# A change to a kernel

A Trainium2 kernel in raw Bass. Each change is traced through the code before it is run; then its result is given, and at the end why.

## The inputs

From the reference program:

~~~python
kernel_name = 'mk_vit_tower_d1_tok_img256_r4_719273'
~~~

The reference program's inputs, by name, type and shape:

~~~text
x: float32 [64, 1, 84, 84]
L0_tok_W: float32 [7, 64]
L0_tok_b: float32 [64]
L0_attn_Q: float32 [8, 32, 64]
L0_attn_K: float32 [8, 32, 64]
L0_attn_VO: float32 [8, 64, 64]
L0_ffn_gamma: float32 [64]
L0_ffn_beta: float32 [64]
L0_ffn_Wr: float32 [64, 8]
L0_ffn_br: float32 [8]
L0_ffn_W1: float32 [8, 64, 128]
L0_ffn_b1: float32 [8, 128]
L0_ffn_W2: float32 [8, 128, 64]
L0_ffn_b2: float32 [8, 64]
~~~

## The kernel

This version passes the check below. Parts that the changes do not touch are left out, as marked.

~~~python
import concourse.bass as bass
from concourse import mybir
from contextlib import ExitStack
F32 = mybir.dt.float32
F32R = mybir.dt.float32r
BF16 = mybir.dt.bfloat16
ALU = mybir.AluOpType
ACT = mybir.ActivationFunctionType
AX = mybir.AxisListType
IMGS, PX, T, D = 64, 84, 64, 64
GRID = 8
HEADS, R = 8, 32
EXPERTS, HID = 8, 128
HALVES, PAIRS = 2, 16
NPAIR = HALVES * PAIRS
GP = 4
GCOL = GP * 2 * T
NG = NPAIR // GP
TOK = IMGS * T
MAPS = 7
FROWS = 64
QCOL = 512
NQ = TOK // (2 * QCOL)
EPS = 1e-5
BIG = -3.0e38
MAGIC = 0x5F3759DF
I32 = mybir.dt.int32
BUSY = (0, 0, 0)
X_BANKS = (0, 1, 2, 3, 5, 6, 7, 5)
def vit_block(nc, x, tok_w, tok_b, wq, wk, wvo, gamma, beta, wr, br, w1, b1, w2, b2,
              ops_c, square_c, pick_c, out):
    ctx = ExitStack()
    with ctx:
        def sb(name, shape, dt=F32):
            return ctx.enter_context(nc.sbuf_tensor(name, shape, dt))
        def sem(name):
            return ctx.enter_context(nc.semaphore(name))
        early = sb("early", [128, IMGS * 2 * PX])
        img = early[0:PX // 2, :].rearrange("r (b s w) -> r b s w", b=IMGS, s=2)
        hid = early[:, 0:4 * QCOL].rearrange("p (b c) -> p b c", b=4)
# ... lines 41 to 77 left out
        gam = sb("gam", [128, 1])
        bet = sb("bet", [128, 1])
        q_s = sb("q_s", [R, HEADS, D])
        k_s = sb("k_s", [R, HEADS, 2, D])
        qk1 = sb("qk1", [128, HEADS * D], F32R)
        qk2 = sb("qk2", [128, HEADS * D], F32R)
        vo = sb("vo", [128, 4, D])
        sc = sb("sc", [128, 2, 512])
        ex = sb("ex", [128, 2, 512])
        pT = sb("pT", [128, 2, 512])
        vv = sb("vv", [128, 2, 2, 4, D])
        mx = sb("mx", [128, 2, HEADS])
        sm = sb("sm", [128, 2, HEADS])
        rs = sb("rs", [128, 2, HEADS])
        oT = sb("oT", [128, NPAIR * T])
        w1_s = sb("w1_s", [128, EXPERTS * HID])
        w1a = sb("w1a", [128, EXPERTS * HID], F32R)
        w1b = sb("w1b", [128, EXPERTS * HID], F32R)
        b1_s = sb("b1_s", [HID, EXPERTS])
        b1f = sb("b1f", [HID, EXPERTS])
        w2_s = sb("w2_s", [HID, EXPERTS, D])
        b2_s = sb("b2_s", [24, D])
        b2r = sb("b2r", [24, D])
        b2p = sb("b2p", [24, 3, D], BF16)
        wr_s = sb("wr_s", [128, EXPERTS])
        wrab = sb("wrab", [128, 2 * EXPERTS], F32R)
        br_s = sb("br_s", [128, EXPERTS])
# ... lines 105 to 119 left out
        banks = ctx.enter_context(nc.psum_tensor("banks", [128, 8, 512], F32))
        ps = [banks[:, b, :] for b in range(8)]
        VPB, TB, OB, SIDE = ps[4], ps[5], ps[6], ps[7]
        YB = ps[6]
        ld_x = [sem(f"ld_x{c}") for c in range(4)]
        ld_row, ld_con, ld_tok, ld_att, ld_ffn, ld_ffp = (sem(n) for n in ("ld_row", "ld_con", "ld_tok", "ld_att", "ld_ffn", "ld_ffp"))
        busy_sb = sem("busy_sb")
        zeroed, consts, wtok_sb, wprep, bias_mm, bias_sb = (sem(n) for n in ("zeroed", "consts", "wtok_sb", "wprep", "bias_mm", "bias_sb"))
        t0_mm, t0_act, t0_dve, t1_mm, t1_act, t1_dve = (sem(n) for n in ("t0_mm", "t0_act", "t0_dve", "t1_mm", "t1_act", "t1_dve"))
        ft_mm, ft_sb, mean_mm, h_mm, h_sb = (sem(n) for n in ("ft_mm", "ft_sb", "mean_mm", "h_mm", "h_sb"))
        qk_mm, qk_half, qk_sb = sem("qk_mm"), sem("qk_half"), sem("qk_sb")
        dve_step = sem("dve_step")
        centred, squared, normed, part1, part2 = (sem(n) for n in ("centred", "squared", "normed", "part1", "part2"))
        xt_mm, xt_act, xt_dve = sem("xt_mm"), sem("xt_act"), sem("xt_dve")
# ... lines 134 to 137 left out
        side_mm, side_free = sem("side_mm"), sem("side_free")
        join_mm, join_sb, mean_sb, lg_sb, pool_step = (sem(n) for n in ("join_mm", "join_sb", "mean_sb", "lg_sb", "pool_step"))
        rstd_sb, gates_mm, gates_sb = sem("rstd_sb"), sem("gates_mm"), sem("gates_sb")
        lead_v, lead_t, gate_sp = sem("lead_v"), sem("lead_t"), sem("gate_sp")
# ... lines 142 to 144 left out
        def halfs(t, f):
            return t[:, 2 * f:2 * f + 2].rearrange("p k a j e -> p (k a j) e")
        def centre(engine, f):
            c = slice(16 * f, 16 * f + 16)
            return engine.tensor_tensor(halfs(xc, f), halfs(h, f), mean[:, c].unsqueeze(2).to_broadcast([128, 16, D]), ALU.subtract)
        def apply(engine, f):
            c = slice(16 * f, 16 * f + 16)
            return engine.tensor_tensor(halfs(sq, f), halfs(xc, f), rstd[:, c].unsqueeze(2).to_broadcast([128, 16, D]), ALU.mult)
        def second_part(engine, f):
            c = slice(16 * f, 16 * f + 16)
            return engine.tensor_tensor(x12[:, c, 1, :], halfs(sq, f), x12[:, c, 0, :], ALU.subtract)
        def gates(engine, link, f):
            up = lambda ap: ap.unsqueeze(2).to_broadcast([128, 16, EXPERTS])
            engine.wait_ge(lead_t, f + 1)
            engine.tensor_scalar(g1[:, :], lead[:, 1, :], 0.5, 0.5, ALU.mult, ALU.add)
            link(engine.tensor_scalar(g2[:, :], lead[:, 1, :], -0.5, 0.5, ALU.mult, ALU.add))
            engine.tensor_tensor(oh1[:, :, :], oh1[:, :, :], up(g1[:, :]), ALU.mult)
            link(engine.tensor_tensor(oh2[:, :, :], oh2[:, :, :], up(g2[:, :]), ALU.mult))
            link(engine.tensor_tensor(oh1[:, :, :], oh1[:, :, :], oh2[:, :, :], ALU.add))
            link(engine.tensor_copy(gp[:, :, 0, :], oh1[:, :, :]))
            link(engine.tensor_tensor(oh2[:, :, :], oh1[:, :, :], gp[:, :, 0, :], ALU.subtract))
            link(engine.tensor_copy(gp[:, :, 1, :], oh2[:, :, :]))
            engine.tensor_tensor(gp[:, :, 2, :], oh2[:, :, :], gp[:, :, 1, :], ALU.subtract).then_inc(gate_sp, 1)
        def attention(slot, side):
            with slot.engine.Fori(0, NG // 4) as i:
                for q in range(2):
                    for p in range(GP):
                        slot(i * 2 + q, q, p, i * (2 * GP) + (q * GP + p), 2)
            for g in range(NG // 2, NG):
                for p in range(GP):
                    slot(g, g % 2, p, g * GP + p, min(2, NG - 1 - g))
                    side(0, (g - NG // 2) * GP + p)
        def feed_forward(step, side, before_loop=lambda: None):
            for k in range(NQ // 2):
                step(k, lambda n: side(1, 8 * k + n))
            before_loop()
            with step.engine.Fori(NQ // 2, NQ) as k:
                step(k, lambda n: None)
        def on(engine):
            def mark(f):
                f.engine = engine
                return f
            return mark
        @block.sync
        def _(sp):
            xv = x.rearrange("b c (r s) w -> r (b c) (s w)", s=2)
            for c in range(4):
                for f in range(HALVES):
                    b = 32 * f + 8 * c
                    sp.dma_start(img[:, b:b + 8, :, :].rearrange("r b s w -> r b (s w)"), xv[:, b:b + 8, :]).then_inc(ld_x[c], 16)
            sp.dma_start(w1_s[0:D, :].rearrange("d (n k) -> d n k", k=HID), w1.rearrange("n d k -> d n k")).then_inc(ld_ffn, 16)
            sp.dma_start(w1_s[D:128, :].rearrange("d (n k) -> d n k", k=HID), w1.rearrange("n d k -> d n k")).then_inc(ld_ffn, 16)
            sp.dma_start(w2_s[:, :, :], w2.rearrange("n k d -> k n d")).then_inc(ld_ffn, 16)
            sp.dma_start(pick_f[:, :, :], pick_c).then_inc(ld_ffn, 16)
            ov = out.rearrange("(f m a) (i q j) e -> f q a m i (j e)", f=HALVES, a=2, i=GRID, q=2)
            for k in range(NQ):
# ... lines 201 to 205 left out
        def _(pool):
            pool.memset(wrep[:, :], 0.0).then_inc(zeroed, 1)
            pool.wait_ge(zeroed, 1)
            for f in range(HALVES):
                pool.dma_start(wrep[64 * f:64 * f + MAPS * GRID, :], tok_w.unsqueeze(1).to_broadcast([MAPS, GRID, D])).then_inc(ld_tok, 16)
                pool.dma_start(wrep[64 * f + MAPS * GRID:64 * f + MAPS * GRID + 1, :], tok_b.rearrange("(a e) -> a e", a=1)).then_inc(ld_tok, 16)
            for f in range(2):
                c = slice(64 * f, 64 * f + 64)
                pool.dma_start(gam[c, :], gamma.rearrange("(e a) -> e a", a=1)).then_inc(ld_ffp, 16)
                pool.dma_start(bet[c, :], beta.rearrange("(e a) -> e a", a=1)).then_inc(ld_ffp, 16)
                pool.dma_start(wr_s[c, :], wr).then_inc(ld_ffp, 16)
            pool.dma_start(br_s[:, :], br.rearrange("(a e) -> a e", a=1).to_broadcast([128, EXPERTS])).then_inc(ld_ffp, 16)
            for c in range(3):
                pool.dma_start(b2_s[8 * c:8 * c + 8, :], b2).then_inc(ld_ffp, 16)
            with nc.allow_non_contiguous_dma(reason="4 KB of biases, hidden unit on partitions"):
                pool.dma_start(b1_s[:, :], b1.rearrange("n k -> k n")).then_inc(ld_ffp, 16)
            steps = [0]
            def link(ins):
                steps[0] += 1
                ins.then_inc(pool_step, 1)
                pool.wait_ge(pool_step, steps[0])
            pool.wait_ge(ld_ffn, 16 * 4)
            pool.tensor_copy(pick[:, :, :], pick_f[:, :, :]).then_inc(wprep, 1)
            pool.wait_ge(ld_ffp, 16 * 11)
            link(pool.tensor_copy(b2p[:, 0, :], b2_s[:, :]))
            link(pool.tensor_tensor(b2r[:, :], b2_s[:, :], b2p[:, 0, :], ALU.subtract))
            link(pool.tensor_copy(b2p[:, 1, :], b2r[:, :]))
            pool.tensor_tensor(b2p[:, 2, :], b2r[:, :], b2p[:, 1, :], ALU.subtract).then_inc(wprep, 1)
            pool.wait_ge(mean_sb, 1)
            pool.wait_ge(h_sb, 2)
            centre(pool, 1).then_inc(centred, 1)
            def norm(n, b):
                pool.wait_ge(r_done, n + 1)
                pool.tensor_tensor(
                    pn[:, b, :].rearrange("p (q o u) -> p o q u", o=2, u=T),
                    ex[:, b, :].rearrange("p (o q u) -> p o q u", o=2, u=T),
                    rs[:, b, :].rearrange("p (o q) -> p o q", o=2).unsqueeze(3).to_broadcast([128, 2, 4, T]),
                    ALU.mult).then_inc(p_norm, 1)
            norm(0, 0)
            @on(pool)
            def slot(g, gb, p, n, left):
                if p < GP - 1 or left >= 1:
                    norm(n + 1, (p + 1) % 2)
            attention(slot, lambda f, step: None)
            pool.wait_ge(mean_sb, 3)
            centre(pool, 1).then_inc(centred, 1)
            pool.wait_ge(rstd_sb, 1)
# ... lines 253 to 257 left out
        def _(act):
            act.dma_start(ops[:, :], ops_c).then_inc(ld_row, 16)
            act.dma_start(square[:, :], square_c).then_inc(ld_con, 16)
            act.dma_start(q_s[:, :, :], wq.rearrange("h r d -> r h d")).then_inc(ld_att, 16)
            for c in range(2):
                act.dma_start(k_s[:, :, c, :], wk.rearrange("h r d -> r h d")).then_inc(ld_att, 16)
            for o in range(2):
                act.dma_start(vo[64 * o:64 * o + 64, :, :], wvo.rearrange("(q o) d e -> o d q e", o=2)[o]).then_inc(ld_att, 16)
            for c in (1, 3):
                act.wait_ge(t0_mm, c + 1)
                act.activation(t0[:, 4 * c:4 * c + 4, :].rearrange("p m w -> p (m w)"), ps[c][:, 0:4 * PX], ACT.Copy).then_inc(t0_act, 1)
            for c in (1, 3):
                act.wait_ge(t1_mm, c + 1)
                act.activation(t1[:, :, 4 * c:4 * c + 4, :].rearrange("w r m i -> w m r i"),
                               ps[4 + c][0:PX, :].rearrange("w (m r i) -> w m r i", m=4, i=GRID), ACT.Copy).then_inc(t1_act, 1)
            act.wait_ge(qk_mm, 1)
            act.activation(qk1[:, :], ps[1][:, :], ACT.Copy, scale=1.0 / 8.0).then_inc(qk_half, 1)
            def residual(f):
                for a in range(2):
                    act.wait_ge(h_mm, 2 * f + a + 1)
                    if f == 0:
                        act.wait_ge(centred, a + 1)
                    act.activation(h[:, 2 * f:2 * f + 2, a, :, :], ps[2 + 2 * f + a][:, :].rearrange("p (q j e) -> p q j e", q=2, e=D),
                                   ACT.Copy).then_inc(h_sb, 1)
            def squares(f, count):
                act.wait_ge(centred, count)
                act.activation(halfs(sq, f), halfs(xc, f), ACT.Square).then_inc(squared, 1)
            def first_part(f, count):
                act.wait_ge(normed, count)
                act.activation(x12[:, 16 * f:16 * f + 16, 0, :].bitcast(F32R), halfs(sq, f), ACT.Copy).then_inc(part1, 1)
            def xt_out(c):
                act.wait_ge(xt_mm, c + 1)
                f, q, a = c // 4, (c // 2) % 2, c % 2
                act.activation(
                    xT[:, :].rearrange("p (f m a j i) -> p f a j m i", f=2, m=PAIRS, a=2, i=GRID)[:, f, a, 4 * q:4 * q + 4],
                    ps[X_BANKS[c]][:, :].rearrange("p (j m i) -> p j m i", j=4, i=GRID), ACT.Copy).then_inc(xt_act, 1)
            squares(0, 2)
            residual(1)
            residual(0)
            squares(1, 3)
            first_part(0, 1)
            xt_out(1)
            xt_out(3)
            def x_twice(g, gb):
                act.wait_ge(x_mm, g + 1)
                act.activation(xd[:, gb, :], SIDE[:, :], ACT.Copy).then_inc(x_sb, 1)
            def prep(k, gb, q, bank=VPB):
                act.wait_ge(prep_mm, k + 1)
                act.activation(gq[:, gb, q, :], bank[:, :], ACT.Copy).then_inc(prep_sb, 1)
            def exps(n, b):
                act.wait_ge(s_sub, n + 1)
                act.activation(ex[:, b, :], sc[:, b, :], ACT.Exp).then_inc(e_done, 1)
            def values(n, b):
                act.wait_ge(v_mm, n + 1)
                act.activation(vv[:, b].rearrange("p a q e -> p (a q e)"), VPB[:, :], ACT.Copy).then_inc(v_sb, 1)
            x_twice(0, 0)
            for k in range(6):
                if k == 3:
                    first_part(1, 2)
                prep(k, k // 4, k % 4, (VPB, ps[2])[k % 2])
            exps(0, 0)
            xt_out(5)
            xt_out(7)
            values(0, 0)
            exps(1, 1)
            @on(act)
            def slot(g, gb, p, n, left):
                act.wait_ge(t_mm, n + 1)
                act.activation(pT[:, p % 2, :], TB[:, :], ACT.Copy).then_inc(t_sb, 1)
                if p == 0 and left >= 1:
                    x_twice(g + 1, 1 - gb)
                if p < GP - 1 or left >= 1:
                    values(n + 1, (p + 1) % 2)
                if p < 2 and left >= 1:
                    prep(n + 6, 1 - gb, p + 2)
                if p >= 2 and left >= 2:
                    prep(n + 6, gb, p - 2)
                if p < 2 or left >= 1:
                    exps(n + 2, p % 2)
                if p == GP - 1:
                    act.wait_ge(o_mm, g + 1)
                    act.activation(
                        oT[:, :].rearrange("p (j c) -> p j c", j=GRID)[:, :, bass.ds(g * (GP * GRID), GP * GRID)].rearrange("p j (m i) -> p j m i", i=GRID),
                        OB[:, 0:GP * T].rearrange("p (m j i) -> p j m i", m=GP, j=GRID), ACT.Copy).then_inc(o_sb, 1)
            def input_out(f, c):
                act.wait_ge(side_mm, 6 * f + 1 + c)
                act.activation(xfT[:, f * 2048 + c * 512:f * 2048 + c * 512 + 512], SIDE[:, :], ACT.Copy).then_inc(side_free, 1)
            def lead_out(f):
                act.wait_ge(lead_v, f + 1)
                act.activation(lead[:, 1, :], lead[:, 0, :], ACT.Tanh, scale=0.5).then_inc(lead_t, 1)
            def gates_out(f):
                act.wait_ge(side_mm, 6 * f + 6)
                act.activation(gT[:, f * 2048:f * 2048 + 1024], SIDE[0:24, :].bitcast(BF16), ACT.Copy).then_inc(side_free, 1)
            def side(f, step):
                if step == (3, 1)[f]:
                    squares(f, 4 + f)
                if step == (6, 5)[f]:
                    first_part(f, 3 + f)
                first = (8, 7)[f]
                if first <= step < first + 4:
                    input_out(f, step - first)
                if step == 13:
                    lead_out(f)
            attention(slot, side)
            @on(act)
            def step(k, side):
                for n in range(EXPERTS):
                    for a in range(2):
                        b = 2 * (n % 2) + a
                        act.wait_ge(u_mm, k * 16 + (2 * n + a + 1))
                        act.activation(hid[:, b, :], ps[b][:, :], ACT.Gelu, bias=b1f[:, n:n + 1]).then_inc(hid_sb, 1)
                    side(n)
                act.wait_ge(y_mm, k * 8 + 8)
                act.activation(yT[:, :], YB[:, :], ACT.Copy).then_inc(y_sb, 1)
            gates_out(0)
            feed_forward(step, side, lambda: gates_out(1))
        @block.vector
        def _(dve):
            steps = [0]
            def link(ins):
                steps[0] += 1
                ins.then_inc(dve_step, 1)
                dve.wait_ge(dve_step, steps[0])
            def rsqrt(y, v, half_v, t, first, last):
                if first == 0:
                    dve.tensor_scalar(half_v, v, -0.5, None, ALU.mult)
                    link(dve.tensor_scalar(y.bitcast(I32), v.bitcast(I32), 1, None, ALU.logical_shift_right))
                    link(dve.tensor_scalar(y.bitcast(I32), y.bitcast(I32), -1.0, float(MAGIC), ALU.mult, ALU.add))
                for _ in range(first, last):
                    link(dve.tensor_tensor(t, y, y, ALU.mult))
                    link(dve.tensor_tensor(t, t, half_v, ALU.mult))
                    link(dve.scalar_tensor_tensor(y, t, 1.5, y, op0=ALU.add, op1=ALU.mult))
            def weights(part):
                if part == 0:
                    dve.wait_ge(ld_ffn, 16 * 4)
                    dve.wait_ge(ld_ffp, 16 * 11)
                    link(dve.tensor_scalar(w1a[:, :], w1_s[:, :], gam[:, :], None, ALU.mult))
                    dve.scalar_tensor_tensor(w1b[:, :], w1_s[:, :], gam[:, :], w1a[:, :].bitcast(F32),
                                             op0=ALU.mult, op1=ALU.subtract).then_inc(wprep, 1)
                    link(dve.tensor_scalar(wrab[:, 0:EXPERTS], wr_s[:, :], gam[:, :], None, ALU.mult))
                    dve.scalar_tensor_tensor(wrab[:, EXPERTS:2 * EXPERTS], wr_s[:, :], gam[:, :], wrab[:, 0:EXPERTS].bitcast(F32),
                                             op0=ALU.mult, op1=ALU.subtract).then_inc(wprep, 1)
                if part == 1:
                    dve.wait_ge(bias_mm, 1)
                    dve.tensor_tensor(b1f[:, :], b1_s[:, :], ps[7][:, 128:136], ALU.add).then_inc(bias_sb, 1)
                    dve.tensor_tensor(brf[:, :], br_s[:, :], ps[7][:, 136:144], ALU.add).then_inc(bias_sb, 1)
            dve.memset(busy[:, :], 1.0).then_inc(busy_sb, 1)
            dve.wait_ge(ld_con, 16)
            dve.tensor_copy(identb[:, :], ident[:, :]).then_inc(consts, 1)
            dve.tensor_copy(fold[:, :], fold_f[:, :]).then_inc(consts, 1)
            dve.wait_ge(ld_tok, 64)
            link(dve.reduce_sum(wavg[:, :], wrep[:, :], axis=AX.X))
            link(dve.tensor_scalar(wavg[:, :], wavg[:, :], 1.0 / D, None, ALU.mult))
            dve.tensor_scalar(wmean[:, :], mask[:, :], wavg[:, :], None, ALU.mult).then_inc(wtok_sb, 1)
            dve.tensor_tensor(wtok[:, :, :], wrep[:, :].unsqueeze(1).to_broadcast([128, GRID, D]),
                              mask[:, :].unsqueeze(2).to_broadcast([128, GRID, D]), ALU.mult).then_inc(wtok_sb, 1)
            for c in (0, 2):
                dve.wait_ge(t0_mm, c + 1)
                dve.tensor_copy(t0[:, 4 * c:4 * c + 4, :].rearrange("p m w -> p (m w)"), ps[c][:, 0:4 * PX]).then_inc(t0_dve, 1)
            for c in (0, 2):
                dve.wait_ge(t1_mm, c + 1)
                dve.tensor_copy(t1[:, :, 4 * c:4 * c + 4, :].rearrange("w r m i -> w m r i"),
                                ps[4 + c][0:PX, :].rearrange("w (m r i) -> w m r i", m=4, i=GRID)).then_inc(t1_dve, 1)
            dve.wait_ge(ft_mm, 1)
            dve.tensor_scalar(feat[:, :], ps[0][:, 0:256], one[:, :], None, ALU.add).then_inc(ft_sb, 1)
            dve.wait_ge(qk_half, 1)
            dve.scalar_tensor_tensor(qk2[:, :], ps[1][:, :], 1.0 / 8.0, qk1[:, :].bitcast(F32),
                                     op0=ALU.mult, op1=ALU.subtract).then_inc(qk_sb, 1)
            dve.wait_ge(mean_mm, 1)
            link(dve.tensor_copy(mean[:, :].rearrange("p (f q a j) -> p f q a j", f=2, q=2, a=2)[:, 0],
                                 ps[0][:, 0:16].rearrange("p (a q j) -> p q a j", a=2, q=2)))
            link(dve.tensor_copy(mean[:, :].rearrange("p (f q a j) -> p f q a j", f=2, q=2, a=2)[:, 1],
                                 ps[6][:, 0:16].rearrange("p (a q j) -> p q a j", a=2, q=2)))
            dve.sem_inc(mean_sb, 1)
            for a in range(2):
                    dve.wait_ge(h_mm, a + 1)
                    for q in range(2):
                        k = q
                        ins = dve.tensor_tensor(
                            xc[:, k, a, :, :], ps[2 + a][:, 256 * q:256 * q + 256].rearrange("p (j e) -> p j e", j=4),
                            mean[:, 8 * k + 4 * a:8 * k + 4 * a + 4].unsqueeze(2).to_broadcast([128, 4, D]), ALU.subtract)
                    ins.then_inc(centred, 1)
            def scale(f, count, one_eps, eps):
                c = slice(16 * f, 16 * f + 16)
                dve.wait_ge(squared, count)
                link(dve.reduce_sum(var[:, c], halfs(sq, f), axis=AX.X))
                link(dve.tensor_scalar(var[:, c], var[:, c], one_eps / D, eps, ALU.mult, ALU.add))
            def newton(f, first=0, last=3):
                c = slice(16 * f, 16 * f + 16)
                rsqrt(rstd[:, c], var[:, c], hvar[:, c], tmp[:, c], first, last)
            def xt_out(c):
                dve.wait_ge(xt_mm, c + 1)
                f, q, a = c // 4, (c // 2) % 2, c % 2
                dve.tensor_copy(
                    xT[:, :].rearrange("p (f m a j i) -> p f a j m i", f=2, m=PAIRS, a=2, i=GRID)[:, f, a, 4 * q:4 * q + 4],
                    ps[X_BANKS[c]][:, :].rearrange("p (j m i) -> p j m i", j=4, i=GRID)).then_inc(xt_dve, 1)
            scale(0, 1, 1.0, EPS)
            newton(0)
            apply(dve, 0).then_inc(normed, 1)
            scale(1, 2, 1.0, EPS)
            dve.wait_ge(part1, 1)
            second_part(dve, 0).then_inc(part2, 1)
            weights(1)
            xt_out(0)
            xt_out(2)
            newton(1)
            apply(dve, 1).then_inc(normed, 1)
            def less_max(n, b):
                dve.wait_ge(s_mm, n + 1)
                raw = banks[:, 2 * b:2 * b + 2, 0:256].rearrange("p o (q u) -> p o q u", u=T)
                peak = mx[:, b, :].rearrange("p (o q) -> p o q", o=2)
                dve.reduce_max(peak, raw, axis=AX.X).then_inc(mx_done, 1)
                dve.wait_ge(mx_done, n + 1)
                dve.tensor_tensor(sc[:, b, :].rearrange("p (o q u) -> p o q u", o=2, u=T), raw,
                                  peak.unsqueeze(3).to_broadcast([128, 2, 4, T]), ALU.subtract).then_inc(s_sub, 1)
            def sums(n, b):
                dve.wait_ge(e_done, n + 1)
                dve.reduce_sum(sm[:, b, :], ex[:, b, :].rearrange("p (h u) -> p h u", u=T), axis=AX.X).then_inc(sm_done, 1)
                dve.wait_ge(sm_done, n + 1)
                dve.reciprocal(rs[:, b, :], sm[:, b, :]).then_inc(r_done, 1)
            dve.wait_ge(part1, 2)
            second_part(dve, 1).then_inc(part2, 1)
            less_max(0, 0)
            sums(0, 0)
            less_max(1, 1)
            xt_out(4)
            xt_out(6)
            weights(0)
            @on(dve)
            def slot(g, gb, p, n, left):
                if p < GP - 1 or left >= 1:
                    sums(n + 1, (p + 1) % 2)
                if p < 2 or left >= 1:
                    less_max(n + 2, p % 2)
            def first_largest(src, onehot, top):
                up = lambda ap: ap.unsqueeze(2).to_broadcast([128, 16, EXPERTS])
                link(dve.reduce_max(top[:, :], src[:, :, :], axis=AX.X))
                link(dve.tensor_tensor(onehot[:, :, :], src[:, :, :], up(top[:, :]), ALU.is_equal))
                link(dve.tensor_tensor(ca[:, :, :], onehot[:, :, :], rev[:, :].unsqueeze(1).to_broadcast([128, 16, EXPERTS]), ALU.mult))
                link(dve.reduce_max(at[:, :], ca[:, :, :], axis=AX.X))
                link(dve.tensor_tensor(onehot[:, :, :], ca[:, :, :], up(at[:, :]), ALU.is_equal))
            def join(f, q):
                k = 2 * f + q
                bank = SIDE if f == 0 else ps[4 + q]
                dve.wait_ge(join_mm, k + 1)
                hk = h[:, k].rearrange("p a j e -> p j a e")
                dve.tensor_tensor(hk, hk, bank[:, :].rearrange("p (j a e) -> p j a e", j=4, e=D), ALU.add).then_inc(join_sb, 1)
            def means(f):
                c = slice(16 * f, 16 * f + 16)
                dve.wait_ge(join_sb, 2 * f + 2)
                link(dve.reduce_sum(mean[:, c], halfs(h, f), axis=AX.X))
                dve.tensor_scalar(mean[:, c], mean[:, c], 1.0 / D, None, ALU.mult).then_inc(mean_sb, 1)
            def gates_out(f):
                dve.wait_ge(gates_mm, f + 1)
                dve.tensor_copy(gT[:, f * 2048 + 1024:f * 2048 + 2048], YB[0:24, :].bitcast(BF16)).then_inc(gates_sb, 1)
            def side(f, step):
                if f == 0 and step < 2:
                    join(0, step)
                if f == 0 and step == 1:
                    means(0)
                if f == 0 and step == 2:
                    dve.wait_ge(mean_sb, 2)
                    centre(dve, f).then_inc(centred, 1)
                if step == (3, 1)[f]:
                    scale(f, 3 + f, 1.0 + EPS, EPS * EPS)
                if f == 0 and step == 4:
                    newton(0)
                if f == 1 and step == 2:
                    newton(1, 0, 1)
                if f == 1 and step == 3:
                    newton(1, 1, 3)
                    dve.sem_inc(rstd_sb, 1)
                if f == 0 and step == 5:
                    apply(dve, f).then_inc(normed, 1)
                if f == 0 and step == 7:
                    dve.wait_ge(part1, 3)
                    second_part(dve, f).then_inc(part2, 1)
                if step == (12, 11)[f]:
                    dve.wait_ge(side_mm, 6 * f + 5)
                    E3 = [128, 16, EXPERTS]
                    two = SIDE[:, 0:256].rearrange("p (s c n) -> p s c n", c=2, n=EXPERTS)
                    link(dve.tensor_tensor(lg[:, :, :], two[:, :, 0, :], brf[:, :].unsqueeze(1).to_broadcast(E3), ALU.add))
                    dve.tensor_tensor(lg[:, :, :], lg[:, :, :], two[:, :, 1, :], ALU.add).then_inc(lg_sb, 1)
                    dve.wait_ge(lg_sb, f + 1)
                    first_largest(lg, oh1, top1)
                if step == (13, 12)[f]:
                    link(dve.scalar_tensor_tensor(lg2[:, :, :], oh1[:, :, :], BIG, lg[:, :, :], op0=ALU.mult, op1=ALU.add))
                    first_largest(lg2, oh2, top2)
                    dve.tensor_tensor(lead[:, 0, :], top1[:, :], top2[:, :], ALU.subtract).then_inc(lead_v, 1)
                if f == 0 and step == 14:
                    gates(dve, link, 0)
            attention(slot, side)
            def result(k, done):
                dve.wait_ge(yt_mm, done)
                hk = h[:, :, :, :, :].rearrange("p k a j e -> p (k a j e)")[:, bass.ds(k * 512, 512)].rearrange(
                    "p (a j e) -> p j a e", a=2, e=D)
                dve.tensor_tensor(hk, hk, ps[7][:, :].rearrange("p (j a e) -> p j a e", j=4, e=D), ALU.add).then_inc(h_out, 1)
# ... lines 555 to 558 left out
            def step(k, side):
                if isinstance(k, int) and k == 0:
                    dve.wait_ge(side_free, 5)
                else:
# ... lines 563 to 565 left out
                dve.tensor_copy(gTs[:, :], gT[:, bass.ds(k * (2 * QCOL), 2 * QCOL)]).then_inc(gts_sb, 1)
                if isinstance(k, int) and k == 0:
                    means(1)
                for n in range(EXPERTS):
                    for a in range(2):
# ... lines 571 to 573 left out
                        if n >= 2:
                            dve.wait_ge(y_mm, k * 8 + (n - 1))
                        dve.tensor_tensor(hw[:, b, :], hid[:, b, :], ps[4 + a][:, :], ALU.mult).then_inc(hw_sb, 1)
                    if n == 0 and not (isinstance(k, int) and k == 0):
                        result(k - 1, k)
                    side(n)
            def second_gates():
                gates_out(1)
                dve.wait_ge(side_free, 10)
                dve.wait_ge(gates_sb, 2)
            feed_forward(step, side, second_gates)
            result(NQ - 1, NQ)
        @block.tensor
        def _(pe):
            def keep_busy(count):
                for _ in range(count):
                    pe.matmul(ps[7][:, :], busy[:, :], busy[:, :].unsqueeze(1).to_broadcast([128, 4, 128]), start=True, stop=True)
            pe.wait_ge(busy_sb, 1)
            keep_busy(BUSY[0])
            pe.wait_ge(ld_row, 16)
            for c in range(4):
                pe.wait_ge(ld_x[c], 32)
                for r in range(2):
                    for q in range(4):
                        b = 32 * (q // 2) + 8 * c + q % 2
                        last = pe.matmul(banks[32 * q:32 * q + 32, c, 0:4 * PX], rowop[:, r, :], img[:, b:b + 7:2, r, :],
                                         start=r == 0, stop=r == 1)
                last.then_inc(t0_mm, 1)
            pe.wait_ge(ld_con, 16)
            for c in range(4):
                pe.wait_ge((t0_dve, t0_act)[c % 2], c // 2 + 1)
                for m in range(4):
                    last = pe.transpose(ps[4 + c][0:PX, 128 * m:128 * m + 128], t0[:, 4 * c + m, :], ident[:, :])
                last.then_inc(t1_mm, 1)
            keep_busy(BUSY[1])
            pe.wait_ge(t1_act, 2)
            pe.wait_ge(t1_dve, 2)
            tv = t1[:, :, :, :].rearrange("w (f a r) m i -> w f a r (m i)", f=2, a=2)
            for r in range(4):
                for f in range(HALVES):
                    last = pe.matmul(ps[0][64 * f:64 * f + 64, 0:256], colop[:, r, :], tv[:, f, :, r, :], start=r == 0, stop=r == 3)
            last.then_inc(ft_mm, 1)
            pe.wait_ge(ld_att, 80)
            for hd in range(HEADS):
                last = pe.matmul(ps[1][:, hd * D:(hd + 1) * D], k_s[:, hd, :, :], q_s[:, hd, :], start=True, stop=True)
            last.then_inc(qk_mm, 1)
            pe.wait_ge(ft_sb, 1)
            pe.wait_ge(wtok_sb, 2)
            for m in range(4):
                f, a = m // 2, m % 2
                last = pe.matmul(ps[6 * f][:, 8 * a:8 * a + 8], feat[64 * f:64 * f + 64, 128 * a:128 * a + 128],
                                 wmean[64 * f:64 * f + 64, :], start=True, stop=True)
            last.then_inc(mean_mm, 1)
            for m in range(4):
                f, a = m // 2, m % 2
                pe.matmul(ps[2 + m][:, :], feat[64 * f:64 * f + 64, 128 * a:128 * a + 128],
                          wtok[64 * f:64 * f + 64, :, :].rearrange("k j e -> k (j e)"), start=True, stop=True).then_inc(h_mm, 1)
            pe.wait_ge(ld_ffn, 16 * 4)
            pe.wait_ge(ld_ffp, 16 * 11)
            for n in range(EXPERTS):
                pe.matmul(ps[7][:, 128 + n:129 + n], w1_s[0:D, n * HID:(n + 1) * HID], bet[0:D, :], start=True, stop=True)
            pe.matmul(ps[7][:, 136:144], bet[0:D, :].to_broadcast([D, 128]), wr_s[0:D, :], start=True, stop=True).then_inc(bias_mm, 1)
            keep_busy(BUSY[2])
            def x_turned(c):
                bank = ps[X_BANKS[c]]
                for j in range(4):
                    last = pe.transpose(bank[:, 128 * j:128 * j + 128], x12[:, 4 * c + j, :, :].rearrange("p a e -> p (a e)"), ident[:, :])
                last.then_inc(xt_mm, 1)
            pe.wait_ge(h_sb, 4)
            pe.wait_ge(part2, 1)
            for c in range(4):
                x_turned(c)
            pe.wait_ge(consts, 2)
            pe.wait_ge(qk_sb, 1)
            pe.wait_ge(xt_act, 2)
            pe.wait_ge(xt_dve, 2)
            def x_twice(g):
                pe.matmul(SIDE[:, :], fold[:, :], xT[:, bass.ds(g * GCOL, GCOL)], start=True, stop=True).then_inc(x_mm, 1)
            def prep(g, q, bank=VPB):
                cols = xT[:, bass.ds(g * GCOL, GCOL)]
                w = slice(128 * q, 128 * q + 128)
                pe.matmul(bank[:, :], qk1[:, w], cols, start=True, stop=False)
                pe.matmul(bank[:, :], qk2[:, w], cols, start=False, stop=True).then_inc(prep_mm, 1)
            def scores(n, gb, p, b):
                for o, a in ((0, 0), (1, 1), (1, 0), (0, 1)):
                    t0 = 128 * p + 64 * a
                    last = pe.matmul(banks[64 * a:64 * a + 64, 2 * b + o, 0:256], xd[64 * o:64 * o + 64, gb, t0:t0 + 64],
                                     gq[64 * o:64 * o + 64, gb, :, t0:t0 + 64], start=True, stop=True)
                last.then_inc(s_mm, 1)
            def values(n, gb, p):
                for a in range(2):
                    for o in range(2):
                        t0 = 128 * p + 64 * a
                        last = pe.matmul(VPB[64 * o:64 * o + 64, 256 * a:256 * a + 256], xd[64 * o:64 * o + 64, gb, t0:t0 + 64],
                                         vo[64 * o:64 * o + 64, :, :].rearrange("p q e -> p (q e)"), start=True, stop=True)
                last.then_inc(v_mm, 1)
            pe.wait_ge(bias_sb, 2)
            x_twice(0)
            for k in range(6):
                if k >= 2:
                    pe.wait_ge(prep_sb, k - 1)
                prep(k // 4, k % 4, (VPB, ps[2])[k % 2])
            pe.wait_ge(x_sb, 1)
            scores(0, 0, 0, 0)
            pe.wait_ge(prep_sb, 6)
            scores(1, 0, 1, 1)
            pe.wait_ge(part2, 2)
            for c in range(4, 8):
                if c == 7:
                    pe.wait_ge(xt_dve, 3)
                x_turned(c)
            values(0, 0, 0)
            pe.wait_ge(xt_dve, 4)
            pe.wait_ge(xt_act, 4)
            @on(pe)
            def slot(g, gb, p, n, left):
                total = NPAIR
                if isinstance(n, int):
                    pe.wait_ge(prep_sb, min(n + 6, total))
                else:
                    pe.wait_ge(prep_sb, n + 6)
                if p == 2 and left >= 1:
                    pe.wait_ge(x_sb, g + 2)
                pe.wait_ge(v_sb, n + 1)
                pe.wait_ge(p_norm, n + 1)
                for q in range(4):
                    last = pe.transpose(TB[:, 128 * q:128 * q + 128], pn[:, p % 2, 128 * q:128 * q + 128], ident[:, :])
                last.then_inc(t_mm, 1)
                if p == 0 and left >= 1:
                    if isinstance(n, int) and n > NPAIR // 2:
                        pe.wait_ge(join_sb, 2)
                    x_twice(g + 1)
                if p < GP - 1:
                    values(n + 1, gb, p + 1)
                elif left >= 1:
                    values(n + 1, 1 - gb, 0)
                if p < 2:
                    scores(n + 2, gb, p + 2, p % 2)
                elif left >= 1:
                    scores(n + 2, 1 - gb, p - 2, p % 2)
                if (p < 2 and left >= 1) or left >= 2:
                    pe.wait_ge(v_sb, n + 2)
                    prep(g + 1 if p < 2 else g + 2, (p + 2) % 4)
                pe.wait_ge(t_sb, n + 1)
                for q in range(4):
                    for a in range(2):
                        last = pe.matmul(OB[64 * a:64 * a + 64, T * p:T * p + T], vv[:, p % 2, a, q, :],
                                         pT[:, p % 2, 128 * q + 64 * a:128 * q + 64 * a + 64], start=q == 0, stop=q == 3)
                if p == GP - 1:
                    last.then_inc(o_mm, 1)
            def outputs(f, q):
                if f == 0 and q == 0:
                    pe.wait_ge(x_sb, NG // 2 + 2)
                if q == 0:
                    pe.wait_ge(o_sb, 4 * f + 4)
                if f == 0 and q == 1:
                    pe.wait_ge(join_sb, 1)
                bank = SIDE if f == 0 else ps[4 + q]
                for j in range(4):
                    c = 256 * (4 * q + j) + 128 * f
                    last = pe.transpose(bank[:, 128 * j:128 * j + 128], oT[:, c:c + 128], ident[:, :])
                last.then_inc(join_mm, 1)
            def gates_turned(f, c):
                bank = (SIDE, YB)[c]
                if c == 0:
                    pe.wait_ge(gate_sp, f + 1)
                    pe.wait_ge(lg_sb, f + 1)
                elif f == 1:
                    pe.wait_ge(y_sb, 2)
                for s in range(8):
                    last = pe.transpose(bank[0:24, :].bitcast(BF16)[:, 128 * s:128 * s + 128],
                                        gp[:, 8 * c + s, :, :].rearrange("p c n -> p (c n)"), identb[:, :])
                last.then_inc((side_mm, gates_mm)[c], 1)
            def input_turned(f, c):
                if c == 0:
                    pe.wait_ge(part2, 3 + f)
                    if f == 0:
                        pe.wait_ge(x_sb, NG)
                if f == 1 and c == 2:
                    pe.wait_ge(h_out, 1)
                if 5 * f + c:
# ... lines 755 to 759 left out
            def logits(f):
                if f == 0:
                    pe.wait_ge(wprep, 4)
                pe.wait_ge(side_free, 5 * f + 4)
                for s in range(16):
                    t = f * 2048 + 128 * s
                    last = pe.matmul(SIDE[:, 16 * s:16 * s + 16], xfT[:, t:t + 128], wrab[:, :], start=True, stop=True)
                last.then_inc(side_mm, 1)
            def hidden(k, n):
                for a in range(2):
                    b = 2 * (n % 2) + a
                    if n >= 2:
                        pe.wait_ge(hid_sb, k * 16 + (2 * (n - 2) + a + 1))
                    cols = xfT[:, bass.ds(k * (2 * QCOL) + a * QCOL, QCOL)]
                    pe.matmul(ps[b][:, :], w1a[:, n * HID:(n + 1) * HID], cols, start=True, stop=False)
                    pe.matmul(ps[b][:, :], w1b[:, n * HID:(n + 1) * HID], cols, start=False, stop=True).then_inc(u_mm, 1)
            def side(f, step):
                if f == 0 and step < 2:
                    outputs(0, step)
                first = (8, 6)[f]
                if first <= step < first + 4:
                    input_turned(f, step - first)
                if step == (12, 10)[f]:
                    logits(f)
                if f == 0 and step >= 14:
                    hidden(0, step - 14)
            attention(slot, side)
            @on(pe)
            def step(k, side):
                def spread(n):
                    for a in range(2):
                        if n >= 1:
                            pe.wait_ge(hw_sb, k * 16 + (2 * (n - 1) + a + 1))
                        pe.matmul(ps[4 + a][:, :], pick[:, n, :], gTs[:, a * QCOL:(a + 1) * QCOL], start=True, stop=True).then_inc(g_mm, 1)
                first = isinstance(k, int) and k == 0
                if not first:
                    hidden(k, 0)
# ... lines 797 to 820 left out
            def turned(done):
                pe.wait_ge(y_sb, done)
                if isinstance(done, int) and done == 1:
                    pe.wait_ge(side_free, 7)
                for j in range(4):
                    last = pe.transpose(ps[7][:, 128 * j:128 * j + 128], yT[:, 128 * j:128 * j + 128], ident[:, :])
                last.then_inc(yt_mm, 1)
# ... lines 828 to 831 left out
            def second_gates():
                gates_turned(1, 0)
                gates_turned(1, 1)
                pe.wait_ge(side_free, 10)
                pe.wait_ge(gates_sb, 2)
            feed_forward(step, side, second_gates)
            turned(NQ)
def _half_size(n):
    import numpy as np
    lo, hi = np.zeros((n // 2, n)), np.zeros((n // 2, n))
    for i in range(n // 2):
        lo[i, 2 * i] = lo[i, 2 * i + 1] = hi[i, 2 * i] = 0.7071067811865476
        hi[i, 2 * i + 1] = -0.7071067811865476
    return lo, hi
def _resize(n, m):
    import numpy as np
    at = (np.arange(m) + 0.5) * n / m - 0.5
    w = np.maximum(0.0, 1.0 - np.abs(at[:, None] - np.arange(n)[None]) * m / n)
    return w / w.sum(1, keepdims=True)
def _constants():
# ... lines 852 to 865 left out
    rev = np.tile(EXPERTS - np.arange(EXPERTS), (128, 1))
    fold = np.tile(np.eye(D), (2, 2))
    mask, one = np.zeros((2, FROWS, GRID)), np.zeros((2, FROWS, 1))
    mask[:, :MAPS * GRID] = np.tile(np.eye(GRID), (MAPS, 1))
# ... lines 870 to 876 left out
_INS = ['x', 'L0_tok_W', 'L0_tok_b', 'L0_attn_Q', 'L0_attn_K', 'L0_attn_VO', 'L0_ffn_gamma', 'L0_ffn_beta', 'L0_ffn_Wr',
        'L0_ffn_br', 'L0_ffn_W1', 'L0_ffn_b1', 'L0_ffn_W2', 'L0_ffn_b2']
_CONST = ['ops', 'square', 'pick']
def kernel(**inputs):
# ... lines 881 to 887 left out
    for name, a in given:
        arrays[f"in_{name}_dram"] = a
        args.append(nc.dram_tensor(f"in_{name}_dram", a.shape, _mybir.dt.from_np(a.dtype), kind="ExternalInput").ap())
    args.append(nc.dram_tensor("out_dram", (IMGS, T, D), _mybir.dt.float32, kind="ExternalOutput").ap())
# ... lines 892 to 895 left out
~~~

## The check

Each version is built for the chip and then run in the instruction-level simulator with its race detector on. The run must end, and the outputs must be finite and agree with the reference within bounds. A version can fail by a data race, a semaphore race, a deadlock, NaN or inf, wrong values, a read of memory that it has not written, or a refusal by the build. The simulator fills memory that was never written with NaN and refuses most reads of bytes that still belong to an earlier tile.

## Change 1, to the kernel above

~~~diff
--- before.py
+++ after.py
@@ -25,7 +25,7 @@
 BIG = -3.0e38
 MAGIC = 0x5F3759DF
 I32 = mybir.dt.int32
-BUSY = (0, 0, 0)
+BUSY = (3, 14, 8)
 X_BANKS = (0, 1, 2, 3, 5, 6, 7, 5)
 def vit_block(nc, x, tok_w, tok_b, wq, wk, wvo, gamma, beta, wr, br, w1, b1, w2, b2,
               ops_c, square_c, pick_c, out):
@@ -270,8 +270,6 @@
                 act.wait_ge(t1_mm, c + 1)
                 act.activation(t1[:, :, 4 * c:4 * c + 4, :].rearrange("w r m i -> w m r i"),
                                ps[4 + c][0:PX, :].rearrange("w (m r i) -> w m r i", m=4, i=GRID), ACT.Copy).then_inc(t1_act, 1)
-            act.wait_ge(qk_mm, 1)
-            act.activation(qk1[:, :], ps[1][:, :], ACT.Copy, scale=1.0 / 8.0).then_inc(qk_half, 1)
             def residual(f):
                 for a in range(2):
                     act.wait_ge(h_mm, 2 * f + a + 1)
@@ -294,6 +292,8 @@
             squares(0, 2)
             residual(1)
             residual(0)
+            act.wait_ge(qk_mm, 1)
+            act.activation(qk1[:, :], ps[6][:, :], ACT.Copy, scale=1.0 / 8.0).then_inc(qk_half, 1)
             squares(1, 3)
             first_part(0, 1)
             xt_out(1)
@@ -420,9 +420,6 @@
                                 ps[4 + c][0:PX, :].rearrange("w (m r i) -> w m r i", m=4, i=GRID)).then_inc(t1_dve, 1)
             dve.wait_ge(ft_mm, 1)
             dve.tensor_scalar(feat[:, :], ps[0][:, 0:256], one[:, :], None, ALU.add).then_inc(ft_sb, 1)
-            dve.wait_ge(qk_half, 1)
-            dve.scalar_tensor_tensor(qk2[:, :], ps[1][:, :], 1.0 / 8.0, qk1[:, :].bitcast(F32),
-                                     op0=ALU.mult, op1=ALU.subtract).then_inc(qk_sb, 1)
             dve.wait_ge(mean_mm, 1)
             link(dve.tensor_copy(mean[:, :].rearrange("p (f q a j) -> p f q a j", f=2, q=2, a=2)[:, 0],
                                  ps[0][:, 0:16].rearrange("p (a q j) -> p q a j", a=2, q=2)))
@@ -457,7 +454,9 @@
             scale(1, 2, 1.0, EPS)
             dve.wait_ge(part1, 1)
             second_part(dve, 0).then_inc(part2, 1)
-            weights(1)
+            dve.wait_ge(qk_half, 1)
+            dve.scalar_tensor_tensor(qk2[:, :], ps[6][:, :], 1.0 / 8.0, qk1[:, :].bitcast(F32),
+                                     op0=ALU.mult, op1=ALU.subtract).then_inc(qk_sb, 1)
             xt_out(0)
             xt_out(2)
             newton(1)
@@ -478,6 +477,7 @@
             dve.wait_ge(part1, 2)
             second_part(dve, 1).then_inc(part2, 1)
             less_max(0, 0)
+            weights(1)
             sums(0, 0)
             less_max(1, 1)
             xt_out(4)
@@ -589,7 +589,6 @@
                 for _ in range(count):
                     pe.matmul(ps[7][:, :], busy[:, :], busy[:, :].unsqueeze(1).to_broadcast([128, 4, 128]), start=True, stop=True)
             pe.wait_ge(busy_sb, 1)
-            keep_busy(BUSY[0])
             pe.wait_ge(ld_row, 16)
             for c in range(4):
                 pe.wait_ge(ld_x[c], 32)
@@ -605,7 +604,6 @@
                 for m in range(4):
                     last = pe.transpose(ps[4 + c][0:PX, 128 * m:128 * m + 128], t0[:, 4 * c + m, :], ident[:, :])
                 last.then_inc(t1_mm, 1)
-            keep_busy(BUSY[1])
             pe.wait_ge(t1_act, 2)
             pe.wait_ge(t1_dve, 2)
             tv = t1[:, :, :, :].rearrange("w (f a r) m i -> w f a r (m i)", f=2, a=2)
@@ -613,10 +611,7 @@
                 for f in range(HALVES):
                     last = pe.matmul(ps[0][64 * f:64 * f + 64, 0:256], colop[:, r, :], tv[:, f, :, r, :], start=r == 0, stop=r == 3)
             last.then_inc(ft_mm, 1)
-            pe.wait_ge(ld_att, 80)
-            for hd in range(HEADS):
-                last = pe.matmul(ps[1][:, hd * D:(hd + 1) * D], k_s[:, hd, :, :], q_s[:, hd, :], start=True, stop=True)
-            last.then_inc(qk_mm, 1)
+            keep_busy(BUSY[0])
             pe.wait_ge(ft_sb, 1)
             pe.wait_ge(wtok_sb, 2)
             for m in range(4):
@@ -628,12 +623,12 @@
                 f, a = m // 2, m % 2
                 pe.matmul(ps[2 + m][:, :], feat[64 * f:64 * f + 64, 128 * a:128 * a + 128],
                           wtok[64 * f:64 * f + 64, :, :].rearrange("k j e -> k (j e)"), start=True, stop=True).then_inc(h_mm, 1)
-            pe.wait_ge(ld_ffn, 16 * 4)
-            pe.wait_ge(ld_ffp, 16 * 11)
-            for n in range(EXPERTS):
-                pe.matmul(ps[7][:, 128 + n:129 + n], w1_s[0:D, n * HID:(n + 1) * HID], bet[0:D, :], start=True, stop=True)
-            pe.matmul(ps[7][:, 136:144], bet[0:D, :].to_broadcast([D, 128]), wr_s[0:D, :], start=True, stop=True).then_inc(bias_mm, 1)
-            keep_busy(BUSY[2])
+            pe.wait_ge(ld_att, 80)
+            pe.wait_ge(mean_sb, 1)
+            for hd in range(HEADS):
+                last = pe.matmul(ps[6][:, hd * D:(hd + 1) * D], k_s[:, hd, :, :], q_s[:, hd, :], start=True, stop=True)
+            last.then_inc(qk_mm, 1)
+            keep_busy(BUSY[1])
             def x_turned(c):
                 bank = ps[X_BANKS[c]]
                 for j in range(4):
@@ -667,7 +662,6 @@
                         last = pe.matmul(VPB[64 * o:64 * o + 64, 256 * a:256 * a + 256], xd[64 * o:64 * o + 64, gb, t0:t0 + 64],
                                          vo[64 * o:64 * o + 64, :, :].rearrange("p q e -> p (q e)"), start=True, stop=True)
                 last.then_inc(v_mm, 1)
-            pe.wait_ge(bias_sb, 2)
             x_twice(0)
             for k in range(6):
                 if k >= 2:
@@ -677,12 +671,19 @@
             scores(0, 0, 0, 0)
             pe.wait_ge(prep_sb, 6)
             scores(1, 0, 1, 1)
+            values(0, 0, 0)
+            pe.wait_ge(ld_ffn, 16 * 4)
+            pe.wait_ge(ld_ffp, 16 * 11)
+            for n in range(EXPERTS):
+                pe.matmul(ps[7][:, 128 + n:129 + n], w1_s[0:D, n * HID:(n + 1) * HID], bet[0:D, :], start=True, stop=True)
+            pe.matmul(ps[7][:, 136:144], bet[0:D, :].to_broadcast([D, 128]), wr_s[0:D, :], start=True, stop=True).then_inc(bias_mm, 1)
             pe.wait_ge(part2, 2)
+            pe.wait_ge(bias_sb, 2)
             for c in range(4, 8):
                 if c == 7:
                     pe.wait_ge(xt_dve, 3)
                 x_turned(c)
-            values(0, 0, 0)
+            keep_busy(BUSY[2])
             pe.wait_ge(xt_dve, 4)
             pe.wait_ge(xt_act, 4)
             @on(pe)
~~~

### Trace

1. The diff in order.
 - BUSY: (0,0,0) becomes (3,14,8), so `keep_busy` now issues matmuls into all 512 columns of ps[7].
 - ACT: the qk1 copy moves behind `residual(0)` and reads ps[6].
 - DVE: the qk2 subtract moves behind `second_part(dve, 0)` and reads ps[6]; `weights(1)` moves behind `less_max(0, 0)`.
 - PE: the two early busy sites go, and BUSY[0] now follows ft_mm. The qk matmuls go after the h matmuls, into ps[6], behind `mean_sb` 1, and BUSY[1] follows.
 - PE: the early `bias_sb` wait is removed. `values(0,0,0)` and the bias matmuls follow `scores(1,...)`, `bias_sb` 2 is waited before x_turned(4), and BUSY[2] follows x_turned(7).

2. BUSY[0], 3 matmuls on ps[7]. The last content there is t1 for c=3, read by ACT. `pe.wait_ge(t1_act, 2)` precedes it. `busy` is set once, and `busy_sb` is waited. Closed.

3. qk in ps[6]. Does it overwrite the mean that DVE reads from `ps[6][:, 0:16]`? Both mean copies go through `link`, and only then comes `dve.sem_inc(mean_sb, 1)`; PE waits for 1. The h matmuls use banks 2..5. Operands: ld_att reaches 16*(1+2+2)=80. Safe.

4. Can the moved qk copy deadlock? ACT does squares(0,2), residual(1), residual(0), then waits qk_mm. PE reaches qk needing only ld_att and mean_sb. ACT then does squares(1,3), which gives squared=2 for DVE, then first_part(0,1) on normed=1. DVE gives part2=1, waits qk_half and issues qk2. PE waits part2 1 only after qk_mm. No cycle.

5. BUSY[1], 14 matmuls on ps[7]: no reader of that bank is outstanding, since the bias matmuls have left this place. x_twice(0) then overwrites SIDE with start=True, in PE order.

6. x_turned(0..3) uses banks 0..3. Bank 0 was read for the mean, bank 1 for t0, and banks 2 and 3 by centring and residual; h_sb 4 and part2 1 cover these. Bank 1 no longer holds qk.

7. values(0,0,0) writes bank 4. The last prep there is k=4, read at prep_sb=5; PE has waited 6. xd is covered by x_sb 1. ACT copies it later, after xt_out(7), and no other VPB write comes before `v_sb`.

8. Bias matmuls write ps[7] columns 128..143. ACT's x_twice(0) read SIDE, and x_sb 1 was waited before scores(0). DVE reads in weights(1) after bias_mm, and PE waits bias_sb 2 before x_turned(4).
 Could DVE block this? less_max(0,0) needs s_mm 1, and bias_mm needs prep_sb 6. ACT's k=3 first_part(1,2) needs normed 2, which DVE issues earlier. exps(0,0) needs s_sub 1, also earlier. It advances.

9. x_turned(4..7): X_BANKS gives 5, 6, 7, 5. Bank 6 held qk; its readers finish by qk_sb 1. Bank 7 held the bias, closed by bias_sb 2. For c=7 PE waits xt_dve 3: xt_out(0), xt_out(2), xt_out(4). DVE reaches xt_out(4) after weights(1), sums(0,0) and less_max(1,1), all satisfiable.

10. BUSY[2], 8 matmuls. After x_turned(7), PE issues `keep_busy(BUSY[2])`, each writing `ps[7][:, :]`, and only then `pe.wait_ge(xt_dve, 4)`. What reads bank 7 then? c=6 was transposed into X_BANKS[6]=7, and its reader is DVE's `xt_out(6)`, the fourth xt_dve increment. PE has seen only 3, which covers xt_out(4). Does another wait order the read? The last waits are part2 2, bias_sb 2 and xt_dve 3, all signalled before xt_out(6). None does.

11. How likely is the overlap? DVE starts xt_out(6) right after xt_out(4), while PE, released by the same xt_dve 3, runs four transposes and then writes bank 7. The read is unordered whatever the timing. The Trainium skill's PSUM page says that TensorE writing and VectorE reading one bank × quadrant together raise a collision error, and that readers mostly get wrong data. If the write comes first, xT for c=6 receives the constant product of ones, so wrong values would also follow.

12. Later users: brf and b1f are written before bias_sb 2, which precedes the logits and the GELU. The left-out lines of input_turned and step do not bear on this.

13. Forecast: every move of qk, bias and values is ordered. The one fault is the busy write to bank 7 against xt_out(6), unordered on every schedule. The race detector should report it before any comparison of values.

Verdict before the run: it fails with a data race (chance of passing: 4 in 100).

### Result

The version failed with a data race.

~~~text
PsumBankConflict: PSUM bank conflict (core 0): PE WRITE(banks) and the earlier DVE READ(banks) both use PSUM bank 7, partitions 0-31, and nothing orders them: the earlier instruction is DVE instruction #63 and engine PE is only synchronized with DVE instructions through #62.
Prior Instruction I-822 : DVE TensorCopy wait:S[xt_mm]>=7 out=[dt.float32r@xT_set+2080:[[4096, 128], [8, 4], [128, 16], [1, 8]]] in=[dt.float32@banks_set+3584:[[4096, 128], [1, 512]]]  update:S[xt_dve]++1
Current Instruction I-1647 :  PE Matmult out=[dt.float32@banks_set+3584:[[4096, 128], [1, 512]]] in=[dt.bfloat16@busy_set:[[128, 128], [0, 4], [1, 128]], dt.bfloat16@busy_set:[[128, 128], [1, 128]]] start_tensor_calc=True stop_tensor_calc=True tile_size=(128, 128) tile_position=(0, 0) 
Prior Instruction Traceback:
  File
~~~

## Trying a fix

Step 10 found this fault. Offset 3584 is 7 × 512, bank 7; `xt_mm` ≥ 7 and `xT_set+2080` mark `xt_out(6)`, DVE #63. `xt_dve` 3 covers only `xt_out(4)`, #62. The `BUSY[2]` matmul needs the fourth increment first.

~~~diff
--- before.py
+++ after.py
@@ -684,6 +684,6 @@
                     pe.wait_ge(xt_dve, 3)
                 x_turned(c)
+            pe.wait_ge(xt_dve, 4)
             keep_busy(BUSY[2])
-            pe.wait_ge(xt_dve, 4)
             pe.wait_ge(xt_act, 4)
             @on(pe)
~~~

`xt_dve` 4 is raised by `xt_out(6)` itself, so all eight writes to bank 7 follow its read. No wait is added and DVE's path to that increment needs nothing PE issues later, so no deadlock is expected. `BUSY[0]` and `BUSY[1]` already follow bank 7's readers, and the next `x_twice` overwrites the bank in PE order. The remaining risk is a fault in the moved qk or bias work that the first one hid. Chance of passing: 92 in 100.

The patched version passed the check.

The pass confirms that the program ends, with values within bounds; it was not run on a chip. The patch cures the fault: the eight busy writes now follow `xt_out(6)`. It gives up their possible overlap with that read and nothing else of the change. One correction: "`xt_dve` 3 covers only `xt_out(4)`" is false, since a count of 3 covers `xt_out(0)`, `xt_out(2)` and `xt_out(4)`.

## Why change 1 failed

The rule comes from the run's message and the Trainium skill's PSUM page: accesses by different engines to one bank × quadrant must be ordered. An overlap raises PSUM_COLLISION, and colliding readers mostly get wrong data, so on a chip the fault is real: a run in which the two overlap would end with that error and could give wrong values.

Before the change, `BUSY = (0, 0, 0)` left each `keep_busy` empty, and its third site stood ahead of `x_turned`.

The trace in hindsight. The forecast was right, for the right cause. Step 10 decided it, by setting the reader's increment against the count that PE already held. The recount holds: ld_att 16*(1+2+2)=80, VPB last filled by prep k=4, bank 5 released at xt_dve 3. Step 12 sets aside the left-out lines of input_turned and step without seeing them; the verdict does not rest on them. The first result showed one conflict; the patched version keeps the moves of steps 4 and 8 and ran to the end. The wrong values of step 11 were not shown by the run, which reported the conflict alone.

To carry over. When a matmul is switched on or moved, even one whose result nobody uses, list the accesses of other engines to the bank and quadrants that it writes, and check that each is ordered with it. For an earlier access, the waits that PE has already passed must cover it, directly or through another engine; a wait that stands after the matmul does not.
